# A change to a kernel

A Trainium2 kernel in raw Bass. Each change is traced through the code before it is run; then its result is given, and at the end why.

## The inputs

From the reference program:

~~~python
kernel_name = 'mk_conv_preact_d4_conv_nhwc768_r4_c496a2'
~~~

The reference program's inputs, by name, type and shape:

~~~text
x: float32 [16, 14, 14, 192]
L0_conv_Wx: float32 [576, 192]
L0_conv_bx: float32 [576]
L0_conv_Wh: float32 [576, 192]
L0_conv_bh: float32 [576]
L0_conv_Wp: float32 [192, 192]
L1_conv_qkv_w: float32 [192, 576]
L1_conv_qkv_b: float32 [576]
L1_conv_proj_w: float32 [192, 192]
L1_conv_proj_b: float32 [192]
L1_conv_rel_pos_h: float32 [31, 16]
L1_conv_rel_pos_w: float32 [31, 16]
L2_conv_gate_w: float32 [8, 192]
L2_conv_fc1_w: float32 [8, 512, 192]
L2_conv_fc1_b: float32 [8, 512]
L2_conv_fc2_w: float32 [8, 192, 512]
L2_conv_fc2_b: float32 [8, 192]
L2_conv_w1_w: float32 [512, 192]
L2_conv_w1_b: float32 [512]
L2_conv_w3_w: float32 [512, 192]
L2_conv_w3_b: float32 [512]
L2_conv_w2_w: float32 [192, 512]
L2_conv_w2_b: float32 [192]
L3_conv_qkv_w: float32 [576, 192]
L3_conv_qkv_b: float32 [576]
L3_conv_proj_w: float32 [192, 192]
L3_conv_proj_b: float32 [192]
L3_conv_rel_pos_h: float32 [27, 16]
L3_conv_rel_pos_w: float32 [27, 16]
~~~

## The kernel

This version passes the check below. Parts that the changes do not touch are left out, as marked.

~~~python
import numpy as np
import concourse.bass as bass
from concourse import mybir
from contextlib import ExitStack
f32, f32r = mybir.dt.float32, mybir.dt.float32r
bf16, fp16 = mybir.dt.bfloat16, mybir.dt.float16
ALU = mybir.AluOpType
ACT = mybir.ActivationFunctionType
AXIS = mybir.AxisListType
B, H, W, C = 16, 14, 14, 192
T = H * W
N = B * T
CP, CB = 96, 2
HEADS, HD = 12, 16
PAIRS = HEADS // 2
G, GC = 32, C // 32
E, F = 8, 512
FB = F // 128
TB = 2 * T
NT = N // TB
TH = T // 2
# ... lines 22 to 24 left out
class Scope:
    def __init__(self, nc, tag):
        self.nc, self.tag, self.stack, self.sems = nc, tag, ExitStack(), []
# ... lines 28 to 35 left out
    def sb(self, name, shape, dt=f32):
        return self.stack.enter_context(self.nc.sbuf_tensor(f"{self.tag}_{name}", shape, dt))
    def ps(self, name, banks=1):
        return self.stack.enter_context(self.nc.psum_tensor(f"{self.tag}_{name}", [128, banks, 512], f32))
    def sem(self, name):
        self.sems.append(self.nc.alloc_semaphore(f"{self.tag}_{name}"))
# ... lines 42 to 54 stand in the diff
            s.sem(n) for n in ("mean_copied", "dev_ready", "dev2", "spread_ready", "std_ready", "rstd_ready"))
        self.shift_ready, self.xn_ready, self.xh_ready, self.eps_ready, self.row_ready = (
            s.sem(n) for n in ("shift_ready", "xn_ready", "xh_ready", "eps_ready", "row_ready"))
        self.low_ready = [s.sem("low0_ready"), s.sem("low1_ready")]
        self.x_chunk = [s.sem(f"x_chunk{n}") for n in range(B // self.CHUNK)]
    def await_images(self, eng, count):
        for k in range(CB):
            eng.wait_ge(self.low_ready[k], count)
    def load(self, sp, x_dram, group_avg):
        sp.dma_start(self.avg[:, :], group_avg).then_inc(self.avg_in, 16)
        for n, loaded in enumerate(self.x_chunk):
            cols = slice(n * self.CHUNK * T, (n + 1) * self.CHUNK * T)
            for k in range(CB):
                sp.dma_start(self.x(k, cols), x_dram[:, k, cols]).then_inc(loaded, 16)
    def statistics(self, dve, mean_sums):
        dve.memset(self.eps[:, :], EPS).then_inc(self.eps_ready, 1)
        for b in range(B):
            if b % self.CHUNK == 0:
                dve.wait_ge(self.x_chunk[b // self.CHUNK], 16 * CB)
            for k in range(CB):
                dve.bn_stats(self.stats[:, k, b, :], self.x(k, slice(b * T, (b + 1) * T))).then_inc(self.chan, 1)
        dve.wait_ge(self.chan, CB * B)
        for k in range(CB):
            for b in range(B):
                dve.bn_aggr(self.mv[:, k, b, :], self.stats[:, k, b, :]).then_inc(self.chan2, 1)
        dve.wait_ge(self.mean_ready, 1)
        dve.tensor_copy(self.mean_g[:, :, :].rearrange("p k b -> p (k b)"), mean_sums).then_inc(self.mean_copied, 1)
        dve.wait_ge(self.mean_copied, 1)
        dve.tensor_tensor(self.dev[:, :, :], self.mv[:, :, :, 0], self.mean_g[:, :, :], ALU.subtract).then_inc(self.dev_ready, 1)
        dve.wait_ge(self.dev_ready, 1)
        dve.tensor_tensor(self.spread[:, :, :], self.dev[:, :, :], self.dev[:, :, :], ALU.mult).then_inc(self.dev2, 1)
        dve.wait_ge(self.dev2, 1)
        dve.tensor_tensor(self.spread[:, :, :], self.spread[:, :, :], self.mv[:, :, :, 1], ALU.add).then_inc(self.spread_ready, 1)
    def normalize(self, dve):
        dve.wait_ge(self.std_ready, 1)
        dve.reciprocal(self.rstd[:, :, :], self.std[:, :, :]).then_inc(self.rstd_ready, 1)
        dve.wait_ge(self.rstd_ready, 1)
        dve.scalar_tensor_tensor(self.shift[:, :, :].rearrange("p k b -> p (k b)"), self.mean_g[:, :, :].rearrange("p k b -> p (k b)"), -1.0,
                                 self.rstd[:, :, :].rearrange("p k b -> p (k b)"), ALU.mult, ALU.mult).then_inc(self.shift_ready, 1)
        dve.wait_ge(self.shift_ready, 1)
        for b in range(B + 1):
            if b < B:
                if b >= 2:
                    self.await_images(dve, b - 1)
                for k in (1, 0):
                    dve.tensor_scalar(self.xn[:, k, b % 2, :], self.x(k, slice(b * T, (b + 1) * T)), self.rstd[:, k, b:b + 1],
                                      self.shift[:, k, b:b + 1], ALU.mult, ALU.add).then_inc(self.xn_ready, 1)
            if b >= 1:
                self.low(dve, b - 1, 0)
    def low(self, eng, b, k):
        cols = slice(b * T, (b + 1) * T)
        eng.wait_ge(self.xh_ready, CB * b + CB)
        eng.wait_ge(self.xn_ready, CB * b + CB)
        eng.tensor_tensor(self.xl[:CP, k, cols], self.xn[:, k, b % 2, :], self.xh[:CP, k, cols].bitcast(f32),
                          ALU.subtract).then_inc(self.low_ready[k], 1)
    def gpsimd(self, pool):
        if self.one_row:
            pool.memset(self.xh[CP:CP + 1, :, :].bitcast(f32), 1.0).then_inc(self.row_ready, 1)
            pool.wait_ge(self.row_ready, 1)
            pool.memset(self.xl[CP:CP + 1, :, :].bitcast(f32), 0.0).then_inc(self.row_ready, 1)
            pool.wait_ge(self.row_ready, 2)
        for b in range(B):
            self.low(pool, b, 1)
    def tensor(self, pe, mean_sums, var_sums):
        pe.wait_ge(self.avg_in, 16)
        pe.wait_ge(self.chan2, CB * B)
        pe.matmul(mean_sums, self.avg[:, :], self.mv[:, :, :, 0], start=True, stop=True).then_inc(self.mean_ready, 1)
        pe.wait_ge(self.spread_ready, 1)
        pe.matmul(var_sums, self.avg[:, :], self.spread[:, :, :], start=True, stop=True).then_inc(self.var_ready, 1)
    def scalar(self, act, var_sums):
        act.wait_ge(self.eps_ready, 1)
        act.wait_ge(self.var_ready, 1)
        act.activation(self.std[:, :, :].rearrange("p k b -> p (k b)"), var_sums, ACT.Sqrt, bias=self.eps[:, :]).then_inc(self.std_ready, 1)
        act.wait_ge(self.shift_ready, 1)
        for b in range(B):
            for k in range(CB):
                cols = slice(b * T, (b + 1) * T)
# ... lines 132 to 137 left out
def product3(pe, out, wh, wl, xh, xl, start=True, stop=True, blocks=CB):
    terms = [(w, x, k) for k in range(blocks) for w, x in ((wh, xh), (wl, xh), (wh, xl))]
    for n, (w, x, k) in enumerate(terms):
        last = pe.matmul(out, w(k), x(k), start=start and n == 0, stop=stop and n == len(terms) - 1)
    return last
def gru_inputs(nc, x_in, group_avg, x_sb, xh, xl, wx_dram, bx_dram, bh_dram, gates_in, cand_in):
    with Scope(nc, "gi") as s:
# ... lines 145 to 151 left out
        ps = s.ps("ps", 4)
        mean_sums, var_sums = (s.ps(n)[:CP, 0, :CB * B] for n in ("mean_sums", "var_sums"))
        norm = GroupNorm(s, lambda k, cols: x_sb[:, k, cols], xh, xl)
# ... lines 155 to 223 left out
def gru(nc, gates_in, cand_in, state, wh_dram, bhn_dram, ident_dram):
    STEPS = 14
    with Scope(nc, "gru") as s:
# ... lines 227 to 239 left out
        tr, tz, zc, rn, cand, tn, kept, new, half = (s.sb(n, [128, 2, 2 * B]) for n in names)
        ps_r, ps_n, ps_z = s.ps("ps_r", 2), s.ps("ps_n", 2), s.ps("ps_z", 2)
        loaded, prep, weights_ready = s.sem("loaded"), s.sem("prep"), s.sem("weights_ready")
        most_ready, most_turned, all_ready, spread, scale_ready = (
            s.sem(n) for n in ("most_ready", "most_turned", "all_ready", "spread", "scale_ready"))
# ... lines 245 to 250 left out
        def two(x):
            return x.rearrange("p (k b) -> p k b", k=2)
        with nc.Block() as block:
# ... lines 254 to 333 left out
            def _(pe):
                HIGH = [(0, 0), (1, 0), (2, 1)]
                LOW = [(0, 0), (2, 1)]
                def gate(out, g, b, part):
                    for m in range(2):
                        for wi, k in HIGH if part in (KEPT_HIGH, NEW_HIGH) else LOW:
                            last = pe.matmul(out[:, b, B * m:B * m + B], wp[:, wi, g, m, :], hp[:, b, part, B * k:B * k + B],
# ... lines 341 to 372 left out
            def _(act):
                with act.Fori(0, T // STEPS) as it:
# ... lines 375 to 382 left out
def gru_out(nc, state, wp_dram, x_sb, x_dram):
    with Scope(nc, "go") as s:
        w = s.sb("w", [128, 2, CB, CP])
        ps = s.ps("ps", 4)
        loaded, summed, added, stored = s.sem("loaded"), s.sem("summed"), s.sem("added"), s.sem("stored")
        with nc.Block() as block:
# ... lines 389 to 397 left out
            def _(pe):
                pe.wait_ge(loaded, 32)
                for n in range(NT):
                    for m in range(CB):
# ... lines 402 to 404 left out
                        for k, rows in ((0, 128), (1, 64)):
                            last = pe.matmul(ps[:CP, i % 4, :TB], w[:rows, k, m, :],
                                             state[:rows, 1:T + 1, k, 2 * n:2 * n + 2].rearrange("p t b -> p b t"),
                                             start=k == 0, stop=k == 1)
                        last.then_inc(summed, 1)
# ... lines 410 to 417 left out
def gru_layer(nc, ins, x_in, y_out):
    with Scope(nc, "l0") as s:
        x_sb = s.sb("x", [CP, CB, N])
        with Scope(nc, "l0g") as s3:
            gates_in = s3.sb("gates_in", [128, T, 3, 4, B], bf16)
            cand_in = s3.sb("cand_in", [128, T, 2, B])
            with Scope(nc, "l0n") as s2:
                xh, xl = s2.sb("xh", [CP, CB, N], f32r), s2.sb("xl", [CP, CB, N], f32r)
                gru_inputs(nc, x_in, ins["group_avg"], x_sb, xh, xl, ins["wx"], ins["bx"], ins["bh"], gates_in, cand_in)
            with Scope(nc, "l0s") as s2:
                state = s2.sb("state", [128, T + 1, 2, B])
                gru(nc, gates_in, cand_in, state, ins["wh"], ins["bhn"], ins["ident128"])
# ... lines 430 to 436 stand in the diff
        q = [s.sb("q_a", [128, N], f32r), s.sb("q_b", [128, N], f32r)]
        k = [s.sb("k_a", [128, N], f32r), s.sb("k_b", [128, N], f32r)]
        rel = s.sb("rel", [128, N], f32r)
        vs = s.sb("vs", [128, 2 * B, 2, 33], f32r)
        w = s.sb("w", [CP + 1, PAIRS, CB, 128])
# ... lines 442 to 444 left out
        rh, rl = s.sb("rh", [128, H + W, 28], f32r), s.sb("rl", [128, H + W, 28], f32r)
        ident = s.sb("ident", [128, TH])
# ... lines 447 to 453 stand in the diff
        S_BANK, ITEM_BANK, T_BANK, O_BANK = 0, 2, 3, 7
        FIRST_BANKS, V_BANK = 4, 6
# ... lines 456 to 462 stand in the diff
        loaded, const_ready, zeroed, q_zero = (s.sem(n) for n in ("loaded", "const_ready", "zeroed", "q_zero"))
        rh_ready, rl_ready, wh_ready, wl_ready = (s.sem(n) for n in ("rh_ready", "rl_ready", "wh_ready", "wl_ready"))
        vh_ready, vl_ready = s.sem("vh_ready"), s.sem("vl_ready")
        wv_in, wvh_ready, wvl_ready, v_summed, v_ready = (s.sem(n) for n in ("wv_in", "wvh_ready", "wvl_ready", "v_summed", "v_ready"))
        item_summed, item_high, item_low = s.sem("item_summed"), s.sem("item_high"), s.sem("item_low")
        qk_moved, rel_moved = ([s.sem(f"{n}_{half}_moved") for half in ("first", "second")] for n in ("qk", "rel"))
        s_summed, mx_ready, mh_ready, ml_ready = (s.sem(n) for n in ("s_summed", "mx_ready", "mh_ready", "ml_ready"))
        x_ready, x_copied, t_summed, p_ready = (s.sem(n) for n in ("x_ready", "x_copied", "t_summed", "p_ready"))
        pl_ready, o_summed, o_ready = (s.sem(n) for n in ("pl_ready", "o_summed", "o_ready"))
# ... lines 472 to 486 stand in the diff
                qk_parts = [m for head in range(2) for m in (
                    (q[head], 64, k[head], 60, 2), (q[head], 0, qk, 64 * head, 32), (q[head], 80, qk, 64 * head, 16),
                    (k[head], 0, qk, 64 * head + 32, 16), (k[head], 16, qk, 64 * head + 32, 16), (k[head], 80, qk, 64 * head + 48, 16))]
                rel_parts = [m for head in range(2) for m in (
                    (q[head], 32, rel, 14 * head, 14), (q[head], 46, rel, 14 * head + 32, 14),
                    (q[head], 96, rel, 14 * head + 64, 14), (q[head], 110, rel, 14 * head + 96, 14))]
                def move(half, parts, moved):
                    cols = slice(half * N // 2, (half + 1) * N // 2)
                    for dst, at, src, first, rows in parts:
                        sp.dma_start(dst[at:at + rows, cols].bitcast(f32),
                                     src[first:first + rows, cols].bitcast(f32)).then_inc(moved[half], 16)
                norm.load(sp, x_in, group_avg)
# ... lines 499 to 507 left out
                sp.wait_ge(item_low, NT)
                move(0, qk_parts, qk_moved)
                sp.wait_ge(item_low, ITEMS)
# ... lines 511 to 539 stand in the diff
            def _(pool):
                pool.memset(mt[:, :, :], 0.0).then_inc(zeroed, 1)
                pool.memset(vs[:, :, :, 32:33].bitcast(f32), 1.0).then_inc(zeroed, 1)
                pool.wait_ge(zeroed, 2)
                norm.gpsimd(pool)
                norm.await_images(pool, B)
                for head in range(2):
                    pool.memset(q[head][:, :].bitcast(f32), 0.0).then_inc(q_zero, 1)
                pool.wait_ge(loaded, 80)
# ... lines 549 to 563 stand in the diff
                    if n == 0:
                        pe.wait_ge(wl_ready, p + 1)
                    bank = item_bank(p, n)
                    if not isinstance(p, int) or p or n == NT:
                        pe.wait_ge(item_low, ITEMS * p + n)
                    elif n >= FIRST_BANKS:
                        pe.wait_ge(item_low, n - FIRST_BANKS + 1)
                    if n < NT:
                        cols = slice(n * TB, (n + 1) * TB)
                        product3(pe, ps[:, bank, :TB], lambda c: wh[:, c, :], lambda c: wl[:, c, :],
                                 lambda c: xh[:, c, cols], lambda c: xl[:, c, cols]).then_inc(item_summed, 1)
                        return
                    q4 = qk[:, :].rearrange("p (b h w) -> p h w b", b=B, h=H)
                    for u in range(2):
                        r = 2 * (n - NT) + u
                        qs = q4[:, r, :, :].rearrange("p w b -> p b w") if r < H else q4[:, :, r - H, :].rearrange("p h b -> p b h")
                        out = ps[:28, bank, u * 224:u * 224 + 224]
                        pe.matmul(out, rh[:, r, :], qs, start=True, stop=False)
                        last = pe.matmul(out, rl[:, r, :], qs, start=False, stop=True)
                    last.then_inc(item_summed, 1)
                def logits_by_query(p, b):
# ... lines 585 to 591 stand in the diff
                        for half in range(2):
                            queries = slice(b * T + half * TH, b * T + (half + 1) * TH)
                            last = pe.matmul(ps[:TH, S_BANK + head, half * T:half * T + T], q[head][:, queries],
                                             k[head][:, keys], start=True, stop=True)
# ... lines 596 to 609 stand in the diff
                        for half in range(2):
                            keys = slice(b * T + half * TH, b * T + (half + 1) * TH)
                            last = pe.matmul(ps[:TH, T_BANK + 2 * (b % 2) + head, half * T:half * T + T], k[head][:, keys],
                                             q[head][:, queries], start=True, stop=True)
# ... lines 614 to 645 stand in the diff
                pe.wait_ge(wvl_ready, 1)
                pe.wait_ge(norm.row_ready, 2)
                for n in range(ITEMS):
                    if n < NT:
                        norm.await_images(pe, 2 * n + 2)
                    item(0, n)
                    for i in values_of_item(n):
                        if i >= 2:
                            pe.wait_ge(v_ready, i - 1)
                        tok = slice(i * TH, (i + 1) * TH)
                        product3(pe, ps[:TH, V_BANK + i % 2, :C], lambda c: xh[:CP, c, tok], lambda c: xl[:CP, c, tok],
# ... lines 657 to 663 stand in the diff
                    act.wait_ge(item_summed, ITEMS * p + n + 1)
                    if n < NT:
                        if isinstance(p, int) and p == 0 and n >= 2:
                            act.wait_ge(item_low, n - 1)
                        act.activation(hx[:, n % 2, :], ps[:, item_bank(p, n), :TB], ACT.Copy, scale=signs[:, 0:1]).then_inc(item_high, 1)
                        return
                    if n == NT and (not isinstance(p, int) or p):
# ... lines 671 to 706 stand in the diff
                    wp = w[:, p] if isinstance(p, int) else w[:, bass.ds(p, 1)].rearrange("c a k n -> c (a k) n")
                    dve.tensor_copy(wh[:, :, :], wp).then_inc(wh_ready, 1)
                    dve.wait_ge(wh_ready, p + 1)
                    dve.tensor_tensor(wl[:, :, :], wp, wh[:, :, :].bitcast(f32), ALU.subtract).then_inc(wl_ready, 1)
                def item(p, n):
                    dve.wait_ge(item_high, ITEMS * p + n + 1)
                    if n < NT:
                        if n % (NT // 2) == 0 and (not isinstance(p, int) or p):
                            dve.wait_ge(qk_moved[n // (NT // 2)], QK_MOVES * p)
                        dve.scalar_tensor_tensor(qk[:, n * TB:(n + 1) * TB], ps[:, item_bank(p, n), :TB], signs[:, 1:2],
                                                 hx[:, n % 2, :].bitcast(f32), ALU.mult, ALU.subtract).then_inc(item_low, 1)
# ... lines 718 to 758 stand in the diff
                dve.wait_ge(wv_in, 32)
                split(dve, wv, wvh[:, :, :], wvl[:, :, :], wvh_ready, wvl_ready, 0)
                dve.wait_ge(loaded, 80)
                split_w(0)
                split(dve, rw, rh[:, :, :], rl[:, :, :], rh_ready, rl_ready, 0)
                norm.normalize(dve)
                for n in range(ITEMS):
                    item(0, n)
                    for i in values_of_item(n):
                        dve.wait_ge(v_summed, i + 1)
# ... lines 769 to 775 stand in the diff
    part = 0 if j < 7 else 32
    n = 2 * (j % 7)
    tile = rel[low + part:low + part + 28, :].rearrange("p (b h w) -> p h b w", b=B, h=H)
    return tile[:, n:n + 2, :, :] if j < 7 else tile.rearrange("p h b w -> p w b h")[:, n:n + 2, :, :]
def project(nc, tag, products, sums, w_dram, b_dram, x_dram, y_dram):
    KC = HEADS * 32 // 128
    SLOTS = 4
    with Scope(nc, tag) as s:
# ... lines 784 to 790 left out
        ps = s.ps("ps", 4)
# ... lines 792 to 796 left out
        with nc.Block() as block:
            @block.sync
            def _(sp):
                sp.dma_start(den[:, :], sums.rearrange("h n -> (h n)").rearrange("(p f) -> p f", p=128)).then_inc(den_in, 16)
                sp.dma_start(w[:, :, :, :], w_dram).then_inc(loaded, 16)
                sp.dma_start(bias[:, :], b_dram).then_inc(loaded, 16)
                for n in range(NT):
                    cols = slice(n * TB, (n + 1) * TB)
                    if n >= SLOTS:
                        sp.wait_ge(added, 2 * (n - SLOTS) + 2)
                    sp.dma_start(hin[:, n % SLOTS, :, :], products[:, :, cols].rearrange("(k h) r n -> (h r) k n", k=KC)).then_inc(slot_in[n % SLOTS], 16)
                    sp.dma_start(xin[:, n % SLOTS, :, :], x_dram[:, :, cols]).then_inc(slot_in[n % SLOTS], 16)
                    if n == 0:
                        sp.wait_ge(rec_stored, 16)
                    for h in range(4):
                        sp.dma_start(rin[32 * h:32 * h + 32, n % SLOTS, :, :],
                                     sums.rearrange("(a k h) n -> h a k n", a=1, h=4)[h, :, :, cols].to_broadcast([32, KC, TB])).then_inc(slot_in[n % SLOTS], 16)
# ... lines 814 to 816 left out
            def _(act):
                act.wait_ge(rec_ready, 1)
                act.dma_start(sums.rearrange("h n -> (h n)").rearrange("(p f) -> p f", p=128), rec[:, :]).then_inc(rec_stored, 16)
# ... lines 820 to 823 left out
            def _(pe):
                pe.wait_ge(loaded, 32)
                for n in range(NT):
                    pe.wait_ge(scaled, n + 1)
                    for m in range(CB):
# ... lines 829 to 831 left out
                        for k in range(KC):
                            last = pe.matmul(ps[:CP, i % 4, :TB], w[:, k, m, :], hn[:, n % 2, k, :], start=k == 0, stop=k == KC - 1)
                        last.then_inc(summed, 1)
# ... lines 835 to 855 left out
def attention_layer(nc, tag, ins, x_in, y_out, scratch):
    with Scope(nc, tag) as s:
        xh, xl = s.sb("xh", [CP + 1, CB, N], f32r), s.sb("xl", [CP + 1, CB, N], f32r)
# ... lines 859 to 863 left out
def route(nc, x_in, group_avg, x_sb, xh, xl, gate_dram, first_dram, ident_dram, w_rows):
    HALVES = 2 * B
    with Scope(nc, "ro") as s:
# ... lines 867 to 869 left out
        first = s.sb("first", [128, E])
# ... lines 871 to 875 left out
        ps = s.ps("ps", 8)
        norm = GroupNorm(s, lambda k, cols: x_sb[:, k, cols], xh, xl)
# ... lines 878 to 881 left out
        with nc.Block() as block:
# ... lines 883 to 892 left out
            def _(pe):
# ... lines 894 to 902 left out
                for i in range(HALVES):
                    last = pe.transpose(ps[:TH, 4, i * E:(i + 1) * E], by_expert[:, i * TH:(i + 1) * TH], ident[:E, :E])
                last.then_inc(turned, 1)
                pe.wait_ge(wt_ready, 2)
                for i in range(HALVES):
                    last = pe.transpose(ps[:2 * E, i // 4, (i % 4) * TH:(i % 4 + 1) * TH], wt[:TH, i, :], ident[:TH, :])
# ... lines 909 to 1004 left out
                def body(e, u, first, last):
                    pe.wait_ge(low_ready, 2 * e + 2)
                    pe.wait_ge(pick_ready, e + 1)
                    for t in range(NT):
                        i = e * NT + t
                        tok = slice(t * TB, (t + 1) * TB)
                        for f in range(FB):
                            if not (first and t == 0):
                                pe.wait_ge(h32_ready, 4 * i + f - 3)
                            rows = slice(f * 128, (f + 1) * 128)
                            product3(pe, ps_u[:, f, :TB], lambda k: w1h[:, u, k, rows], lambda k: w1l[:, u, k, rows],
                                     lambda k: xh[:, k, tok], lambda k: xl[:, k, tok]).then_inc(up_summed, 1)
                        if not (first and t < 2):
                            pe.wait_ge(wb_ready, i - 1)
                        pe.matmul(ps_w[:CP, t % 2, :TB], pick[:, u, :], w_rows[:, tok], start=True, stop=True).then_inc(wb_summed, 1)
                        if not (first and t == 0):
                            down(i - 1, (t - 1) % NT, u if t else 1 - u)
                    if last:
                        down(e * NT + NT - 1, NT - 1, u)
# ... lines 1024 to 1026 left out
                def body(e, u, first, last):
                    act.wait_ge(small_in[u], 48 * ((e - u) // 2 + 1) if isinstance(e, int) else 24 * (e - u) + 48)
                    for t in range(NT):
                        i = e * NT + t
                        for f in range(FB):
                            act.wait_ge(up_summed, 4 * i + f + 1)
                            if f == 0 and not (first and t < 2):
                                act.wait_ge(down_summed, 2 * i - 2)
                            act.activation(hh[:, t % 2, f, :], ps_u[:, f, :TB], ACT.Gelu, bias=b1[:, u, f:f + 1]).then_inc(hh_ready, 1)
                            if not (first and t == 0 and f < 2):
                                act.wait_ge(hl_ready, 4 * i + f - 1)
                            act.activation(h32[:, f % 2, :], ps_u[:, f, :TB], ACT.Gelu, bias=b1[:, u, f:f + 1]).then_inc(h32_ready, 1)
                        act.wait_ge(wb_summed, i + 1)
                        if not (first and t < 2):
                            act.wait_ge(y_ready, 2 * i - 2)
                        act.activation(wb[:, t % 2, :], ps_w[:CP, t % 2, :TB], ACT.Copy).then_inc(wb_ready, 1)
# ... lines 1043 to 1062 left out
                def body(e, u, first, last):
                    for t in range(NT):
                        i = e * NT + t
                        for f in range(FB):
                            dve.wait_ge(h32_ready, 4 * i + f + 1)
                            dve.tensor_tensor(hl[:, t % 2, f, :], h32[:, f % 2, :], hh[:, t % 2, f, :].bitcast(f32),
                                              ALU.subtract).then_inc(hl_ready, 1)
                        if not (first and t == 0):
                            weigh(i - 1, (t - 1) % NT, u if t else 1 - u)
                        if t == 3 and not last:
                            prepare(e + 1, 1 - u)
                    if last:
                        weigh(e * NT + NT - 1, NT - 1, u)
# ... lines 1076 to 1079 left out
                def body(e, u, first, last):
                    for t in range(NT):
                        for m in range(CB):
                            pool.wait_ge(y_ready, (e * NT + t) * 2 + m + 1)
                            x = x_sb[:, m, t * TB:(t + 1) * TB]
                            pool.tensor_tensor(x, x, y[:, t % 2, m, :], ALU.add).then_inc(x_added, 1)
# ... lines 1086 to 1190 left out
        xh, xl = s.sb("xh", [CP, CB, N], f32r), s.sb("xl", [CP, CB, N], f32r)
# ... lines 1192 to 1198 left out
    if only in (None, 0):
# ... lines 1200 to 1218 left out
    cols = [rows[:, part, :, head] for head in range(2) for part in (0, 0, 1, 1)]
# ... lines 1220 to 1286 left out
~~~

## The check

Each version is built for the chip and then run in the instruction-level simulator with its race detector on. The run must end, and the outputs must be finite and agree with the reference within bounds. A version can fail by a data race, a semaphore race, a deadlock, NaN or inf, wrong values, a read of memory that it has not written, or a refusal by the build. The simulator fills memory that was never written with NaN and refuses most reads of bytes that still belong to an earlier tile.

## Change 1, to the kernel above

~~~diff
--- before.py
+++ after.py
@@ -42,13 +42,22 @@
         return self.sems[-1]
 class GroupNorm:
     CHUNK = 4
-    def __init__(self, s, x, xh, xl, one_row=False, xn=None):
+    def __init__(self, s, x, xh, xl, one_row=False, place=None):
         self.x, self.xh, self.xl, self.one_row = x, xh, xl, one_row
-        self.stats, self.mv = s.sb("stats", [CP, CB, B, 6]), s.sb("mv", [CP, CB, B, 2])
-        self.dev, self.spread, self.mean_g, self.std, self.rstd, self.shift = (
-            s.sb(n, [CP, CB, B]) for n in ("dev", "spread", "mean_g", "std", "rstd", "shift"))
-        self.avg, self.eps = s.sb("avg", [CP, CP]), s.sb("eps", [CP, 1])
-        self.xn = s.sb("xn", [CP, CB, 2, T]) if xn is None else xn
+        shapes = dict(stats=[CP, CB, B, 6], mv=[CP, CB, B, 2], dev=[CP, CB, B], spread=[CP, CB, B], mean_g=[CP, CB, B],
+                      std=[CP, CB, B], rstd=[CP, CB, B], shift=[CP, CB, B], avg=[CP, CP], eps=[CP, 1], xn=[CP, CB, 2, T])
+        if place is None:
+            bufs = {n: s.sb(n, shape) for n, shape in shapes.items()}
+        else:
+            bufs, at = {}, 0
+            for n, shape in shapes.items():
+                size = int(np.prod(shape[1:]))
+                dims = {f"d{k}": d for k, d in enumerate(shape[1:])}
+                names = " ".join(dims)
+                bufs[n] = place[:, at:at + size].rearrange(f"p ({names}) -> p {names}", **dims)
+                at += size
+        self.stats, self.mv, self.dev, self.spread, self.mean_g = (bufs[n] for n in ("stats", "mv", "dev", "spread", "mean_g"))
+        self.std, self.rstd, self.shift, self.avg, self.eps, self.xn = (bufs[n] for n in ("std", "rstd", "shift", "avg", "eps", "xn"))
         self.x_in, self.avg_in, self.chan, self.chan2, self.mean_ready, self.var_ready = (
             s.sem(n) for n in ("x_in", "avg_in", "chan", "chan2", "mean_ready", "var_ready"))
         self.mean_copied, self.dev_ready, self.dev2, self.spread_ready, self.std_ready, self.rstd_ready = (
@@ -430,7 +439,9 @@
                 gru_out(nc, state, ins["wp"], x_sb, y_out)
 def attention(nc, tag, x_in, group_avg, xh, xl, v, wv_dram, bv_dram, w_dram, signs_dram, rel_dram, sel_dram, ident_dram, products, sums):
     ITEMS = NT + H
-    ITEMS_OF_STEP = [2 if i in (5, 9, 13, 16, 17) else 1 if 1 <= i <= 17 else 0 for i in range(B + 4)]
+    ITEMS_OF_STEP = [0] + 4 * [1] + 9 * [2] + 2 * [0]
+    LAG = 4
+    EARLY = 12
     QK_MOVES, REL_MOVES = 12 * 16, 8 * 16
     with Scope(nc, tag) as s:
         qk = s.sb("qk", [128, N], f32r)
@@ -447,7 +458,7 @@
         hx = s.sb("hx", [128, 2, TB], f32r)
         mx = s.sb("mx", [128, 2, 4])
         mt = s.sb("mt", [128, 2, 64])
-        p32, ph, pl = s.sb("p32", [128, 2, 2, TB]), s.sb("ph", [128, 3, 2, TB], f32r), s.sb("pl", [128, 2, 2, TB], f32r)
+        p32, ph, pl = s.sb("p32", [128, 2, 2, TB]), s.sb("ph", [128, 4, 2, TB], f32r), s.sb("pl", [128, 2, 2, TB], f32r)
         o = s.sb("o", [33, 2, 2, TB])
         sel = s.sb("sel", [128, T])
         ps = s.ps("ps", 8)
@@ -456,7 +467,7 @@
         def item_bank(p, n):
             return ITEM_BANK + n % FIRST_BANKS if isinstance(p, int) and p == 0 else ITEM_BANK
         norm = GroupNorm(s, lambda block, cols: q[block][:CP, cols].bitcast(f32), xh, xl, one_row=True,
-                         xn=p32[:CP, :, :, T:])
+                         place=v[:CP, :, :].rearrange("p i c -> p (i c)"))
         wv, bias_v = p32[:CP, 0, :, :C], p32[:TH, 1, 0, :C]
         mean_sums, var_sums = ps[:CP, 0, :CB * B], ps[:CP, 1, :CB * B]
         rw = rel[:, :(H + W) * 28].bitcast(f32).rearrange("p (n c) -> p n c", c=28)
@@ -472,15 +483,25 @@
         o_free = [s.sem("even_free"), s.sem("odd_free")]
         def two(x):
             return x.rearrange("p (h k) -> p h k", h=2)
-        def for_all_pairs(eng, body):
-            with eng.Fori(0, PAIRS - 1) as p:
-                body(p, False)
-            body(PAIRS - 1, True)
+        def for_all_pairs(eng, step):
+            for i in range(B):
+                step(0, i, True, False)
+            with eng.Fori(1, PAIRS - 1) as p:
+                for i in range(B):
+                    step(p, i, False, False)
+            for i in range(B + LAG):
+                step(PAIRS - 1, i, False, True)
+        def image(p, i, lag, first):
+            if i - lag >= B or (first and i < lag):
+                return None
+            return (p, i - lag) if i >= lag else (p - 1, i - lag + B)
+        def behind(p, b, n):
+            return b >= n or not isinstance(p, int) or p > 0
         def values_of_item(n):
             return [i for i in (2 * n, 2 * n + 1) if i < 2 * B]
         def items_of_step(i):
             first = sum(ITEMS_OF_STEP[:i])
-            return list(range(first, first + ITEMS_OF_STEP[i]))
+            return list(range(first, first + ITEMS_OF_STEP[i])) if i < B else []
         with nc.Block() as block:
             @block.sync
             def _(sp):
@@ -511,29 +532,31 @@
                 move(0, rel_parts, rel_moved)
                 move(1, qk_parts, qk_moved)
                 move(1, rel_parts, rel_moved)
-                def body(p, last):
-                    for j in range(NT):
-                        sp.wait_ge(o_ready, p * B + 2 * j + 2)
-                        cols = slice(j * TB, (j + 1) * TB)
-                        sp.dma_start(products[bass.ds(p * 2, 2), :, cols].rearrange("h r n -> r h n"),
-                                     o[0:32, j % 2, :, :]).then_inc(o_free[j % 2], 16)
-                        sp.dma_start(sums[bass.ds(p * 2, 2), cols].rearrange("(a h) n -> a h n", a=1),
-                                     o[32:33, j % 2, :, :]).then_inc(o_free[j % 2], 16)
-                        if last:
-                            continue
-                        if j == 2:
-                            sp.wait_ge(t_summed, p * B + B // 2)
-                        if 2 <= j < 4:
-                            move(0, qk_parts[6 * (j - 2):6 * (j - 2) + 6], qk_moved)
-                        if j == 5:
-                            sp.wait_ge(item_low, ITEMS * (p + 1) + ITEMS)
-                            move(0, rel_parts, rel_moved)
-                        if j == 6:
-                            sp.wait_ge(t_summed, p * B + B)
-                            move(1, qk_parts, qk_moved)
-                        if j == 7:
-                            move(1, rel_parts, rel_moved)
-                for_all_pairs(sp, body)
+                def store(p, j):
+                    sp.wait_ge(o_ready, p * B + 2 * j + 2)
+                    cols = slice(j * TB, (j + 1) * TB)
+                    pair = bass.ds(p * 2, 2)
+                    sp.dma_start(products[pair, :, cols].rearrange("h r n -> r h n"), o[0:32, j % 2, :, :]).then_inc(o_free[j % 2], 16)
+                    sp.dma_start(sums[pair, cols].rearrange("(a h) n -> a h n", a=1), o[32:33, j % 2, :, :]).then_inc(o_free[j % 2], 16)
+                def step(p, i, first, last):
+                    if i == 0 and not first:
+                        sp.wait_ge(t_summed, p * B)
+                        move(1, qk_parts, qk_moved)
+                    if i == 2 and not first:
+                        move(1, rel_parts, rel_moved)
+                    now = image(p, i, LAG, first)
+                    if now and now[1] % 2 == 1:
+                        store(now[0], now[1] // 2)
+                    if last:
+                        return
+                    if i == 9:
+                        sp.wait_ge(t_summed, p * B + B // 2)
+                    if i in (9, 11):
+                        move(0, qk_parts[6 * (i // 11):6 * (i // 11) + 6], qk_moved)
+                    if i == 13:
+                        sp.wait_ge(item_low, ITEMS * (p + 1) + ITEMS)
+                        move(0, rel_parts, rel_moved)
+                for_all_pairs(sp, step)
                 for slot in range(2):
                     sp.wait_ge(o_free[slot], 16 + PAIRS * 8 * B)
             @block.gpsimd
@@ -549,15 +572,16 @@
                 for b in range(B):
                     for head in range(2):
                         pool.tensor_copy(k[head][:, b * T:(b + 1) * T], sel[:, :]).then_inc(const_ready, 1)
-                def body(p, last):
-                    for b in range(B):
-                        g = p * B + b
-                        pool.wait_ge(p_ready, 2 * g + 2)
-                        if b >= 2:
-                            pool.wait_ge(o_summed, g - 1)
-                        pool.tensor_tensor(pl[:TH, b % 2, :, :], p32[:TH, b % 2, :, :], ph[:TH, b % 3, :, :].bitcast(f32),
-                                           ALU.subtract).then_inc(pl_ready, 1)
-                for_all_pairs(pool, body)
+                def step(p, i, first, last):
+                    if i >= B:
+                        return
+                    g = p * B + i
+                    pool.wait_ge(p_ready, 2 * g + 2)
+                    if behind(p, i, 2):
+                        pool.wait_ge(o_summed, g - 1)
+                    pool.tensor_tensor(pl[:TH, i % 2, :, :], p32[:TH, i % 2, :, :], ph[:TH, i % 4, :, :].bitcast(f32),
+                                       ALU.subtract).then_inc(pl_ready, 1)
+                for_all_pairs(pool, step)
             @block.tensor
             def _(pe):
                 def item(p, n):
@@ -585,7 +609,7 @@
                     if b % (B // 2) == 0:
                         pe.wait_ge(qk_moved[b // (B // 2)], QK_MOVES * (p + 1))
                         pe.wait_ge(rel_moved[b // (B // 2)], REL_MOVES * (p + 1))
-                    if b >= 1:
+                    if behind(p, b, 1):
                         pe.wait_ge(mx_ready, p * B + b)
                     keys = slice(b * T, (b + 1) * T)
                     for head in range(2):
@@ -596,14 +620,14 @@
                     last.then_inc(s_summed, 1)
                 def maxima_to_rows(p, b):
                     pe.wait_ge(ml_ready, p * B + b + 1)
-                    if b >= 1:
+                    if behind(p, b, 1):
                         pe.wait_ge(x_copied, 2 * (p * B + b))
                     for half in range(2):
                         last = pe.matmul(ps[64:128, O_BANK, half * TH:half * TH + TH], mt[:TH, half, :], ident[:TH, :], start=True, stop=True)
                     last.then_inc(x_ready, 1)
                 def logits_by_key(p, b):
                     pe.wait_ge(x_copied, 2 * (p * B + b) + 2)
-                    if b >= 2:
+                    if behind(p, b, 2):
                         pe.wait_ge(p_ready, 2 * (p * B + b) - 2)
                     queries = slice(b * T, (b + 1) * T)
                     for head in range(2):
@@ -614,32 +638,33 @@
                     last.then_inc(t_summed, 1)
                 def weigh_values(p, b):
                     pe.wait_ge(pl_ready, p * B + b + 1)
-                    if b == 0:
-                        pe.wait_ge(vl_ready, p + 1)
-                    else:
+                    if b in (0, EARLY):
+                        pe.wait_ge(vl_ready, 2 * p + (1 if b == 0 else 2))
+                    if behind(p, b, 1):
                         pe.wait_ge(o_ready, p * B + b)
                     for head in range(2):
                         for half in range(2):
                             lhs = vs[:TH, 2 * b + half, head, :]
                             out = ps[:33, O_BANK, head * T:head * T + T]
-                            pe.matmul(out, lhs, ph[:TH, b % 3, head, half * T:half * T + T], start=half == 0, stop=False)
+                            pe.matmul(out, lhs, ph[:TH, b % 4, head, half * T:half * T + T], start=half == 0, stop=False)
                             last = pe.matmul(out, lhs, pl[:TH, b % 2, head, half * T:half * T + T], start=False, stop=half == 1)
                     last.then_inc(o_summed, 1)
-                def body(p, last):
-                    for i in range(B + 4):
-                        items = [] if last else items_of_step(i)
-                        if i < B:
-                            logits_by_query(p, i)
-                        if 1 <= i <= B:
-                            maxima_to_rows(p, i - 1)
-                        for n in items[:1]:
-                            item(p + 1, n)
-                        if i >= 4:
-                            weigh_values(p, i - 4)
-                        if 1 <= i <= B:
-                            logits_by_key(p, i - 1)
-                        for n in items[1:]:
-                            item(p + 1, n)
+                def step(p, i, first, last):
+                    items = [] if last else items_of_step(i)
+                    if i < B:
+                        logits_by_query(p, i)
+                    now = image(p, i, 1, first)
+                    if now:
+                        maxima_to_rows(*now)
+                    for n in items[:1]:
+                        item(p + 1, n)
+                    before = image(p, i, LAG, first)
+                    if before:
+                        weigh_values(*before)
+                    if now:
+                        logits_by_key(*now)
+                    for n in items[1:]:
+                        item(p + 1, n)
                 norm.tensor(pe, mean_sums, var_sums)
                 pe.wait_ge(zeroed, 2)
                 pe.wait_ge(rl_ready, 1)
@@ -657,7 +682,7 @@
                                  lambda c: wvh[:, c, :], lambda c: wvl[:, c, :]).then_inc(v_summed, 1)
                 pe.wait_ge(v_ready, 2 * B)
                 pe.wait_ge(item_low, ITEMS)
-                for_all_pairs(pe, body)
+                for_all_pairs(pe, step)
             @block.scalar
             def _(act):
                 def item(p, n):
@@ -671,36 +696,38 @@
                         for half in range(2):
                             act.wait_ge(rel_moved[half], REL_MOVES * p)
                     act.activation(rel_out(rel, n - NT, 0), rel_in(ps, item_bank(p, n)), ACT.Copy).then_inc(item_high, 1)
-                def body(p, last):
-                    for i in range(1, B + 4):
-                        items = [] if last else items_of_step(i)
-                        if i <= B:
-                            b = i - 1
-                            cols = slice(b * T, (b + 1) * T)
-                            act.wait_ge(x_ready, p * B + b + 1)
-                            for head in range(2):
-                                r = 64 + 32 * head
-                                act.activation(q[head][64:66, cols], ps[r:r + 2, O_BANK, :T], ACT.Copy).then_inc(x_copied, 1)
-                        for n in items[:1]:
-                            item(p + 1, n)
-                        if 2 <= i <= B + 1:
-                            c = i - 2
-                            act.wait_ge(t_summed, p * B + c + 1)
-                            if c >= 3:
-                                act.wait_ge(o_summed, p * B + c - 2)
-                            if c >= 2:
-                                act.wait_ge(pl_ready, p * B + c - 1)
-                            banks = ps[:TH, T_BANK + 2 * (c % 2):T_BANK + 2 * (c % 2) + 2, :TB]
-                            act.activation(ph[:TH, c % 3, :, :], banks, ACT.Exp).then_inc(p_ready, 1)
-                            act.activation(p32[:TH, c % 2, :, :], banks, ACT.Exp).then_inc(p_ready, 1)
-                        for n in items[1:]:
-                            item(p + 1, n)
+                def step(p, i, first, last):
+                    items = [] if last else items_of_step(i)
+                    now = image(p, i, 1, first)
+                    if now:
+                        pair, b = now
+                        cols = slice(b * T, (b + 1) * T)
+                        act.wait_ge(x_ready, pair * B + b + 1)
+                        for head in range(2):
+                            r = 64 + 32 * head
+                            act.activation(q[head][64:66, cols], ps[r:r + 2, O_BANK, :T], ACT.Copy).then_inc(x_copied, 1)
+                    for n in items[:1]:
+                        item(p + 1, n)
+                    now = image(p, i, 2, first)
+                    if now:
+                        pair, b = now
+                        g = pair * B + b
+                        act.wait_ge(t_summed, g + 1)
+                        if behind(pair, b, 4):
+                            act.wait_ge(o_summed, g - 3)
+                        if behind(pair, b, 2):
+                            act.wait_ge(pl_ready, g - 1)
+                        banks = ps[:TH, T_BANK + 2 * (b % 2):T_BANK + 2 * (b % 2) + 2, :TB]
+                        act.activation(ph[:TH, b % 4, :, :], banks, ACT.Exp).then_inc(p_ready, 1)
+                        act.activation(p32[:TH, b % 2, :, :], banks, ACT.Exp).then_inc(p_ready, 1)
+                    for n in items[1:]:
+                        item(p + 1, n)
                 norm.scalar(act, var_sums)
                 act.wait_ge(loaded, 80)
                 act.wait_ge(rl_ready, 1)
                 for n in range(ITEMS):
                     item(0, n)
-                for_all_pairs(act, body)
+                for_all_pairs(act, step)
             @block.vector
             def _(dve):
                 def split_w(p):
@@ -718,41 +745,45 @@
                         return
                     dve.tensor_tensor(rel_out(rel, n - NT, 64), rel_in(ps, item_bank(p, n)), rel_out(rel, n - NT, 0).bitcast(f32),
                                       ALU.subtract).then_inc(item_low, 1)
-                def body(p, last):
-                    for i in range(B + 4):
-                        items = [] if last else items_of_step(i)
-                        if i < B:
-                            g = p * B + i
-                            dve.wait_ge(s_summed, g + 1)
-                            dve.tensor_reduce(mx[:TH, i % 2, :], ps[:TH, S_BANK:S_BANK + 2, :TB].rearrange("p c (h k) -> p c h k", h=2),
-                                              AXIS.X, ALU.max).then_inc(mx_ready, 1)
-                            m = mx[:TH, i % 2, :].rearrange("p (c h) -> p h c", c=2)
-                            high, low = mt[:TH, :, 0:33:32], mt[:TH, :, 1:34:32]
-                            dve.wait_ge(mx_ready, g + 1)
-                            if i >= 1:
-                                dve.wait_ge(x_ready, g)
-                            dve.tensor_copy(high.bitcast(f32r), m).then_inc(mh_ready, 1)
-                            dve.wait_ge(mh_ready, g + 1)
-                            dve.tensor_tensor(low, m, high, ALU.subtract).then_inc(ml_ready, 1)
-                        if i == 0 and not last:
-                            split_w(p + 1)
-                        if i == 1:
-                            vp = v[:TH, :, bass.ds(p * 32, 32)].rearrange("t i (h d) -> t i h d", h=2)
-                            vhi, vlo = vs[:TH, :, :, 0:HD], vs[:TH, :, :, HD:2 * HD]
-                            dve.tensor_copy(vhi, vp).then_inc(vh_ready, 1)
-                            dve.wait_ge(vh_ready, p + 1)
-                            dve.tensor_tensor(vlo, vp, vhi.bitcast(f32), ALU.subtract).then_inc(vl_ready, 1)
-                        for n in items[:1]:
-                            item(p + 1, n)
-                        if i >= 4:
-                            c = i - 4
-                            j = c // 2
-                            dve.wait_ge(o_summed, p * B + c + 1)
-                            if c % 2 == 0:
-                                dve.wait_ge(o_free[j % 2], 8 * B * p + 32 * (j // 2) + 16)
-                            dve.tensor_copy(o[:, j % 2, :, c % 2 * T:c % 2 * T + T], two(ps[:33, O_BANK, :TB])).then_inc(o_ready, 1)
-                        for n in items[1:]:
-                            item(p + 1, n)
+                def step(p, i, first, last):
+                    items = [] if last else items_of_step(i)
+                    if i < B:
+                        g = p * B + i
+                        dve.wait_ge(s_summed, g + 1)
+                        dve.tensor_reduce(mx[:TH, i % 2, :], ps[:TH, S_BANK:S_BANK + 2, :TB].rearrange("p c (h k) -> p c h k", h=2),
+                                          AXIS.X, ALU.max).then_inc(mx_ready, 1)
+                        m = mx[:TH, i % 2, :].rearrange("p (c h) -> p h c", c=2)
+                        high, low = mt[:TH, :, 0:33:32], mt[:TH, :, 1:34:32]
+                        dve.wait_ge(mx_ready, g + 1)
+                        if behind(p, i, 1):
+                            dve.wait_ge(x_ready, g)
+                        dve.tensor_copy(high.bitcast(f32r), m).then_inc(mh_ready, 1)
+                        dve.wait_ge(mh_ready, g + 1)
+                        dve.tensor_tensor(low, m, high, ALU.subtract).then_inc(ml_ready, 1)
+                    if i == 0 and not last:
+                        split_w(p + 1)
+                    for n in items[:1]:
+                        item(p + 1, n)
+                    now = image(p, i, LAG, first)
+                    if now:
+                        pair, c = now
+                        j = c // 2
+                        dve.wait_ge(o_summed, pair * B + c + 1)
+                        if c % 2 == 0:
+                            dve.wait_ge(o_free[j % 2], 8 * B * pair + 32 * (j // 2) + 16)
+                        dve.tensor_copy(o[:, j % 2, :, c % 2 * T:c % 2 * T + T], two(ps[:33, O_BANK, :TB])).then_inc(o_ready, 1)
+                    if i == 1:
+                        split_v(p, slice(0, 2 * EARLY), 2 * p + 1)
+                    if i == LAG - 1:
+                        split_v(p, slice(2 * EARLY, 2 * B), 2 * p + 2)
+                    for n in items[1:]:
+                        item(p + 1, n)
+                def split_v(p, halves, count):
+                    vp = v[:TH, halves, bass.ds(p * 32, 32)].rearrange("t i (h d) -> t i h d", h=2)
+                    vhi, vlo = vs[:TH, halves, :, 0:HD], vs[:TH, halves, :, HD:2 * HD]
+                    dve.tensor_copy(vhi, vp).then_inc(vh_ready, 1)
+                    dve.wait_ge(vh_ready, count)
+                    dve.tensor_tensor(vlo, vp, vhi.bitcast(f32), ALU.subtract).then_inc(vl_ready, 1)
                 norm.statistics(dve, mean_sums)
                 for slot in range(2):
                     dve.memset(o[:, slot, :, :], 0.0).then_inc(o_free[slot], 16)
@@ -769,7 +800,7 @@
                         dve.tensor_tensor(v[:TH, i, :], ps[:TH, V_BANK + i % 2, :C], bias_v, ALU.add).then_inc(v_ready, 1)
                 dve.wait_ge(v_ready, 2 * B)
                 dve.wait_ge(zeroed, 2)
-                for_all_pairs(dve, body)
+                for_all_pairs(dve, step)
 def rel_in(ps, bank):
     return ps[:28, bank, :448].rearrange("p (u b w) -> p u b w", u=2, b=B)
 def rel_out(rel, j, low):
~~~

### Trace

1. Hunks in order.
   - GroupNorm: `place` replaces `xn`, and all twelve norm buffers can be carved from one AP.
   - Constants: `ITEMS_OF_STEP`, `LAG`, `EARLY`.
   - Buffers: `ph` goes from 3 to 4 slots, and the norm scratch moves from own tensors and `p32` into `v`.
   - `for_all_pairs` becomes a step pipeline that runs across pairs, with `image` and `behind`.
   - SP: stores lag by 4 images, and the `move` calls are re-placed.
   - Pool: `ph[b % 4]`, waits through `behind`.
   - PE: `vl_ready` counts 2 per pair, and the order of a step changes.
   - ACT: exp into `ph[b % 4]`, `o_summed` at g-3.
   - DVE: `v` split in two parts, `o` copies at `LAG`.

2. Layout of `place`, in floats per partition. stats 0-192, mv 192-256, dev to 288, spread to 320, mean_g to 352, std to 384, rstd to 416, shift to 448, avg 448-544, eps 544, xn 545-1329. In xn `[CP, CB, 2, T]`, k=0 is 545-937, k=1 slot 0 is 937-1133, and k=1 slot 1 is 1133-1329. A row `v[:, i, :]` is 192 floats, so v[4] is 768-960, v[5] is 960-1152 and v[6] is 1152-1344. Pool's xn operand (k=1) therefore lies under v[4], v[5] and v[6].

3. Does something still use the small statistics when v[0] to v[2] are written? avg is read by PE, finished before `std_ready`; eps by ACT, also before `std_ready`. rstd and shift are used in the loops; the last `low(dve, 15, 0)` waits `xh_ready` at 2*15+2 = 32 and `xn_ready` at 32. The ACT line that produces xh is left out, but 32 is 16 images by 2 blocks, so that count covers ACT's loop. These closes hold.

4. Does Pool finish with xn k=1 before `v[:TH, i, :]` is written? The reader is `self.low(pool, b, 1)`, taking `self.xn[:, 1, b % 2, :]` and raising `low_ready[1]`. DVE's waits on it are `if b >= 2: self.await_images(dve, b - 1)`; the last is b=15, count 14. At b=16 DVE runs only `low(dve, 15, 0)`, which waits on `xh_ready` and `xn_ready`, not on Pool. After `normalize`, Pool images 14 (slot 0) and 15 (slot 1) may be pending as far as DVE knows.

5. Does a later wait close it? DVE does `item(0, n)`, then `dve.wait_ge(v_summed, i + 1)` and `dve.tensor_tensor(v[:TH, i, :], ...)`. `item` waits `item_high`, from ACT, which waits `item_summed`, from PE. PE waits `norm.await_images(pe, 2 * n + 2)`: 2 at n=0, 6 at n=2, 8 at n=3, and 16 only at n=7. `values_of_item` gives v[4], v[5] at n=2 and v[6] at n=3. At those points the highest proven count of `low_ready[1]` is 14, from DVE's own wait.

6. Is there another path from Pool? PE waits `zeroed` at 2 and `row_ready` at 2, both raised before Pool's `low` loop. For p=0, DVE's `item` takes no `qk_moved` wait. `loaded` is waited by DVE before `normalize`, so it cannot carry Pool's later images. `q_zero` is raised after Pool's `await_images(pool, B)`, but none of the printed waits of DVE, PE or ACT on the way to v[6] uses it. ACT's left-out lines sit around the xh activation; the count in step 3 uses only its increments. The overview in the Trainium skill states that engines run in parallel and synchronize only through semaphores. So Pool's read of xn[:, 1, 0, :] for image 14 is unordered with the writes of v[4] and v[5], and its read of xn[:, 1, 1, :] for image 15 with v[5] and v[6]. Before the change xn was `p32[:CP, :, :, T:]`, whose next writer is the first exp, behind PE's count of 16. In practice Pool would probably finish much earlier, so values may be right; the ordering is nevertheless missing.

7. Remaining places. `ITEMS_OF_STEP` has 1+4+9+2 = 16 entries summing to 4+18 = 22 = `ITEMS` (8+14). Items and entries agree.

8. `vs`: in step 1 DVE rewrites halves 0-24 after `o_summed` for image 13 of the last pair; images 12-15 use halves 24-32. In step 3 it rewrites these after image 15. `vl_ready` 2p+1 and 2p+2 match the waits at b=0 and b=12.

9. `ph`: exp of g waits `o_summed` at g-3, so image g-4 has left slot b%4. `p32` waits `pl_ready` at g-1, and Pool's `pl` waits `o_summed` at g-1; each frees the slot of g-2. PE's `logits_by_key(g)` waits `p_ready` 2g-2, both exps of g-2. No cycle appears: at step i, the needed exp is image i-3, needing the weighing of image i-7, issued at step i-3.

10. SP moves. At i=9 the wait is `t_summed` p*16+8. PE's image 7 product at step 8 follows item 9 at step 7, whose wait `item_low` 22(p+1)+9 proves items 0-8 written, so qk's first half is ready. The second half moves at step 0 of the next pair, after `t_summed` p*16 and the earlier full `item_low` wait. DVE's item 4 at step 5 waits `qk_moved[1]` at `QK_MOVES` times the pair index, which covers that move. `rel_moved` is waited likewise before rel is overwritten.

11. `o_free`: per slot four stores of two DMAs, 4*32 = 128 = 8B per pair, matching 8*B*pair+32*(j//2)+16. O_BANK keeps rows 0-33 and 64-128 in separate quadrants.

12. Space: `ph` grows by 2*392*4 = 3136 bytes; the removed scratch is 545*4 = 2180 bytes, so the net is 956 bytes. The total cannot be formed, since some allocations are left out.

13. Weighing: the pipeline itself closes on its waits. The one fault is the xn placement in `v`: the last two Pool reads have no order with DVE's writes of v[4] to v[6]. A detector that works from semaphore ordering would report it whatever the timing. The forecast is a data race, met in the prologue before any pair runs; the residual doubt is that the accesses seldom overlap in time.

Verdict before the run: it fails with a data race (chance of passing: 21 in 100).

### Result

The version failed with a data race.

~~~text
RaceCondition: Single-core race (core 0)
WRITE(l1_v) without proper synchronization with prior op READ(l1_v) which is Pool instruction #40, but this WRITE is only synchronized with Pool instructions through #39.
Prior Instruction I-3951 :  PL TensorTensor wait:S[l1a_xn_ready]>=30 out=[dt.float32r@l1_xl_set+5880:[[6272, 96], [1, 196]]] in=[dt.float32@l1_v_set+937:[[6144, 96], [1, 196]], dt.float32@l1_xh_set+5880:[[6272, 96], [1, 196]]] op=AluOpType.subtract  update:S[l1a_low1_ready]++1
Current Instruction I-7181 : DVE TensorTensor wait:S[l1a_v_summed]>=5 out=[dt.float32@l1_v_set+768:[[6144, 98], [1, 192]]] in=[dt.float32@l1a_ps_set+3072:[[4096, 98], [1, 192]], dt.float32@l1a_p32_set+784:[[1568, 98], [1, 192]]] op=AluOpType.add  update:S[l1a_v_ready]++1
~~~

## Trying a fix

Steps 4 to 6 found this fault. Pool #40 reads `l1_v` at 937, xn k=1 slot 0, for image 14 (`xn_ready` 30); DVE, ordered only through #39, writes v[4] at 768 after `v_summed` 5. The repair gives DVE count 16 of `low_ready[1]` before v[4], covering image 15 under v[5] and v[6] too.

~~~diff
--- before.py
+++ after.py
@@ -797,4 +797,6 @@
                     item(0, n)
                     for i in values_of_item(n):
+                        if i == 4:
+                            norm.await_images(dve, B)
                         dve.wait_ge(v_summed, i + 1)
                         dve.tensor_tensor(v[:TH, i, :], ps[:TH, V_BANK + i % 2, :C], bias_v, ALU.add).then_inc(v_ready, 1)
~~~

Before v[4] DVE now waits for count 16 on both `low_ready` semaphores, so Pool's reads for images 14 and 15 precede v[4], v[5] and v[6]. Pool's `low` loop needs only `xh_ready` and `xn_ready`, whose DVE part is already issued, so a deadlock is unlikely. No space or count changes. The doubt left is a second fault in the pair pipeline, which the stop in the prologue would have hidden; its printed waits appear to close. Chance of passing: 87 in 100.

The patched version passed the check.

The pass confirms that DVE's wait closes the reported pair, but the patched version was not run on a chip. The patch cures the fault: the count of 16 covers Pool's reads for images 14 and 15 before `v[4]` is written. It gives up the overlap of those reads with DVE's writes from `v[4]` on. A wait right after `norm.normalize(dve)` would also do, giving up more.

## Why change 1 failed

The rule that decides the case is in the message: the write is ordered only behind Pool instructions up to the one before the read. In the earlier kernel `xn` lay in `p32[:CP, :, :, T:]`, next written by the first exp, behind PE's wait for 16 images. A chip could be harmed: the Trainium skill's overview calls unsynced concurrent access to the same memory a real hazard. The failing version was not run on a chip, so no corruption was observed.

The trace in hindsight. The forecast was right. Steps 4 to 6 decided it, and the message names step 6's first pair.

Step 1 is false twice. "all twelve norm buffers" should be eleven: the keys of `shapes` run from `stats` to `xn`. "the order of a step changes", said of PE, is wrong: query logits, maxima, first item, weighing, key logits and remaining items stand in the same order before and after.

Step 3's close on xh and step 6's search for another path rested partly on left-out ACT lines; the result settles step 6. Step 6's remark that Pool "would probably finish much earlier" was a guess and was not tested. The patched version retains the pipeline judged sound in steps 7 to 11 and passes.

To carry over. When scratch is moved into a buffer that a later phase writes, check that each new write is ordered, by the writing engine's own wait, an explicit drain or a chain of other engines' waits, after the last access of every other engine, and for a compute instruction of DVE, ACT or Pool also of the writing one, to the bytes that it overwrites; here the double-buffering wait in the loop covered only earlier iterations.
